# Attention, LoRA feed-forward and top-two mixture-of-experts over eight sequences

A Trainium2 kernel in raw Bass, and a series of changes to it. Each change is traced through the code, then its result is given.

The kernel pipelines eight sequences over nine rounds: round n runs the attention of sequence n beside the feed-forward and gate of sequence n - 1, and a routing phase and an expert phase over `TILES` tiles follow. A round is an opening list of products and then 35 steps, in which PE issues scores, one filler piece, probability-value (`pv`) products and transposes, while ACT and DVE empty the PSUM banks. `psum_plan` gives each PSUM tile of a round a bank and a use number k. `full[i]` counts fills of bank i and `free[i]` counts drains plus one initial increment by PE, and `rd.start` offsets both by the uses of earlier rounds. SP moves inputs and results, and Pool gathers and scatters token rows for the experts.

## The inputs

The reference program's inputs, by name, type and shape:

~~~text
x: float32 [8, 512, 256]
itok_B_0_7: int32 [8]
L0_cond_weight: float32 [8, 256, 256]
L0_cond_bias: float32 [8, 256]
L0_attn_W_Q: float32 [256, 256]
L0_attn_W_K: float32 [256, 256]
L0_attn_W_V: float32 [256, 256]
L0_attn_W_o: float32 [256, 256]
L0_cond2_wi: float32 [1024, 256]
L0_cond2_wo: float32 [256, 1024]
L0_cond2_common_wi_a: float32 [16, 256]
L0_cond2_common_wi_b: float32 [1024, 16]
L0_cond2_common_wo_a: float32 [16, 1024]
L0_cond2_common_wo_b: float32 [256, 16]
L0_cond2_experts_wi_a: float32 [8, 16, 256]
L0_cond2_experts_wi_b: float32 [8, 1024, 16]
L0_cond2_experts_wo_a: float32 [8, 16, 1024]
L0_cond2_experts_wo_b: float32 [8, 256, 16]
L0_ffn_w1: float32 [8, 256, 512]
L0_ffn_b1: float32 [8, 512]
L0_ffn_w2: float32 [8, 512, 512]
L0_ffn_b2: float32 [8, 512]
L0_ffn_w3: float32 [8, 512, 256]
L0_ffn_b3: float32 [8, 256]
L0_ffn_gate_w: float32 [256, 8]
L0_ffn_gate_b: float32 [8]
~~~

## The kernel

This version passes the check below. Parts that the changes do not touch are left out, as marked.

~~~python
from contextlib import ExitStack
import concourse.bass as bass
from concourse import mybir
F32 = mybir.dt.float32
F32R = mybir.dt.float32r
BF16 = mybir.dt.bfloat16
I32 = mybir.dt.int32
U32 = mybir.dt.uint32
ALU = mybir.AluOpType
ACT = mybir.ActivationFunctionType
AX = mybir.AxisListType
P = 128
B, S, D = 8, 512, 256
KD = D // P
TB = S // P
HEADS, DH = 16, 16
STRIP = 64
HC = HEADS * STRIP // P
PART = 32
F = 1024
KF = F // P
R = 16
LORA = D + F + F + D
NE = 8
H = 512
KH = H // P
NT = B * TB
ROW = D + NE
AHEAD = 4
HIT_GROUP = NT // 4
TILES = (2 * B * S + NE * (P - 1)) // P
TW = TILES + TILES % 2
ROUTE_REST = 3072
BIG = 1.0e30
PV_BANK = 6
UNITS = TB * HEADS
PAIR = 2
T_LAG, PV_LAG = 1, 2
INV_LAG, RT_LAG, NORM_LAG = 1, 2, 3
STEPS = UNITS // PAIR + NORM_LAG
def units_at(step):
    def units(n):
        return range(PAIR * n, PAIR * n + PAIR) if 0 <= PAIR * n < UNITS else ()
    def tile(n):
        per = HEADS // PAIR
        return n // per if 0 <= n < UNITS // PAIR and n % per == per - 1 else None
    return (units(step), units(step - T_LAG), units(step - PV_LAG),
            tile(step - INV_LAG), tile(step - RT_LAG), tile(step - NORM_LAG))
HID_EARLY = 2
H_PIECES = 4
FILLERS = ([(("hid", j), k) for j in range(HID_EARLY, KF) for k in range(KD)] +
           [(("h", t), piece) for t in range(TB) for piece in range(H_PIECES)] +
           [(("x1", t2), 0) for t2 in range(TB // 2)] + [(("ht", k), 0) for k in range(KD)] +
           [(None, 0), (("gate", 0), 0), (("softmax", 0), 0)])
def filler_at(step):
    return FILLERS[step] if step < len(FILLERS) else (None, 0)
def opening(attends, feeds):
    strips = [[(w, g) for w in ("qs", "ks")] for g in range(HC)]
    qk = [("q", 0), ("k", 0), ("q", 1), ("k", 1)]
    order = [("cond", o) for o in range(KD)]
    for n in range(2 * KD):
        order += [("fold_i", n), qk[n]]
    dense = [("v", 0), ("v", 1), ("x1t", 0), ("x1t", 1)]
    for n in range(4):
        order += [dense[n], ("fold_o", n)] + strips[n]
    for j in range(HID_EARLY):
        order += [("hid", j)] + strips[4 + 2 * j] + strips[5 + 2 * j]
    ours = ("cond", "q", "k", "v", "qs", "ks")
    return [n for n in order if (attends if n[0] in ours else feeds)]
def psum_plan(attends, feeds):
    rings = {"linear": [0, 1, 2, 3, 7], "score": [0, 1, 2], "filler": [3, 7], "t": [4, 5],
             "pv": [PV_BANK]}
    if not attends:
        rings["filler"] = rings["linear"]
    turn = dict.fromkeys(rings, 0)
    uses = [0] * 8
    plan = {}
    def take(name, kind):
        bank = rings[kind][turn[kind] % len(rings[kind])]
        turn[kind] += 1
        plan[name] = (bank, uses[bank])
        uses[bank] += 1
    for name in opening(attends, feeds):
        take(name, "linear")
    for step in range(STEPS):
        ss, ts, pvs, _, rt, _ = units_at(step) if attends else ((), (), (), None, None, None)
        for s in ss:
            take(("s", s), "score")
        name, piece = filler_at(step)
        if feeds and name is not None and piece == 0 and name[0] != "softmax":
            take(name, "filler")
        for pv in pvs:
            if pv % HEADS == 0:
                take(("pv", pv // HEADS), "pv")
        for t in ts:
            take(("t", t), "t")
        if rt is not None:
            take(("rt", rt), "t")
    return plan, uses
assert len(FILLERS) <= STEPS
class Round:
    first_plan, first_uses = psum_plan(True, False)
    full_plan, full_uses = psum_plan(True, True)
    last_plan, last_uses = psum_plan(False, True)
    def __init__(self, b):
        first = isinstance(b, int) and b == 0
        last = isinstance(b, int) and b == B
        self.opening = opening(not last, not first)
        self.n = b
        self.b = None if last else b
        self.p = None if first else b - 1
        self.plan = Round.first_plan if first else Round.last_plan if last else Round.full_plan
    def start(self, i, more=0):
        if isinstance(self.n, int) and self.n == 0:
            return more
        return self.n * Round.full_uses[i] + (Round.first_uses[i] - Round.full_uses[i] + more)
    @staticmethod
    def total(i):
        return Round.first_uses[i] + (B - 1) * Round.full_uses[i] + Round.last_uses[i]
def build_kernel(nc, xT, x_cond_w, x_cond_b, itok, wq, wk, wv, wo, wi_t, wo_t, lora_c, lora_e,
                 gate_w, gate_b, w1, w2, w3, b1, b2, b3, ident, maskd, tri, sel, iota_r, iota_t,
                 tok, thr, out):
    hrows = nc.dram_tensor("hrows", [B * S, ROW], F32, kind="Internal").ap()
# ... lines 124 to 126 left out
    with outer:
        def sb(name, shape, dt, ctx=outer):
            return ctx.enter_context(nc.sbuf_tensor(name, shape, dt))
        def sem(name):
            return outer.enter_context(nc.semaphore(name))
        bank = [outer.enter_context(nc.psum_tensor(f"bank{i}", [P, 512], F32)) for i in range(8)]
# ... lines 133 to 288 left out
        N_CONST, N_MID, N_RC = 6, 7, 5
        BX, BT1, BT2, BL1, BL2, BL3 = 0, 1, 2, 3, 4, 5
        block = outer.enter_context(nc.Block())
        def filled(eng, name, rd):
            i, k = rd.plan[name]
            eng.wait_ge(full[i], rd.start(i, k + 1))
        def drained(eng, name, rd):
            i, k = rd.plan[name]
            eng.wait_ge(free[i], rd.start(i, k + 2))
        def vacant(eng, name, rd, after=()):
            least = {rd.plan[name][0]: rd.plan[name][1] + 1}
            for other in after:
                i, k = rd.plan[other]
                least[i] = max(least.get(i, 0), k + 2)
            for i, v in least.items():
                eng.wait_ge(free[i], rd.start(i, v))
        def at(name, rd):
            return bank[rd.plan[name][0]]
        def done(ins, name, rd):
            ins.then_inc(full[rd.plan[name][0]], 1)
        def taken(ins, name, rd):
            ins.then_inc(free[rd.plan[name][0]], 1)
        FOLDS = 2 * KD + KF // 2
        def fold_index(n):
            return n[1] + (2 * KD if n[0] == "fold_o" else 0)
        def on_act(t):
            return t % 4 == 3
        before_b = [Round.total(i) for i in range(8)]
        PRE_BANK, ID_BANK = 0, 1
        b_uses = [1, 1] + [0] * (8 - 2)
        before_c = [before_b[i] + b_uses[i] for i in range(8)]
        @block.sync
        def _(sp):
            sp.dma_start(itok_sb[:, :], itok).then_inc(s_itok, 16)
            sp.dma_start(wq_raw[:, :, :], wq).then_inc(s_const, 16)
            sp.wait_ge(s_itok, 16)
            def expert_of(b):
                return sp.value_load(itok_sb[0:1, bass.ds(b, 1)], min_val=0, max_val=NE - 1)
            def load_in(b, e):
                sp.dma_start(x_in[:, :, :], xT[bass.ds(b, 1), :, :, :].rearrange("o p k t -> (o p) k t")
                             ).then_inc(s_in, 16)
                sp.dma_start(wc_sb[:, :, :], x_cond_w[bass.ds(e, 1), :, :, :].rearrange("o p k t -> (o p) k t")
                             ).then_inc(s_in, 16)
                sp.dma_start(bc_sb[:, :], x_cond_b[bass.ds(e, 1), :, :].rearrange("o p k -> (o p) k")
                             ).then_inc(s_in, 16)
            def load_lora(e):
                for r, c in ((R, 0), (3 * R, D + F)):
                    sp.dma_start(lora[r:r + R, :], lora_e[bass.ds(e, 1), :, c:c + D + F].rearrange("o r n -> (o r) n")
                                 ).then_inc(s_lora, 16)
            def load_res(b):
                sp.dma_start(x_res[:, :, :], xT[bass.ds(b, 1), :, :, :].rearrange("o p k t -> (o p) k t")
                             ).then_inc(s_xres, 16)
            def value(rd, name, more):
                i, k = rd.plan[name]
                v = rd.start(i, k + more)
                return v if isinstance(v, int) else sp.snap(v)
            def wait_for(rd, sems, names, values):
                for name, v in zip(names, values):
                    sp.wait_ge(sems[rd.plan[name][0]], v)
                    sp.sem_inc(s_tick, 1)
            conds = [("cond", o) for o in range(KD)]
# ... lines 350 to 352 left out
            def turn(rd, last=False):
                if rd.b is not None:
                    if not last:
                        b1_ = rd.b + 1 if isinstance(rd.b, int) else sp.snap(rd.b + 1)
                        e_next = expert_of(b1_)
                        v_read = value(rd, conds[-1], 1)
                        v_cond = [value(rd, n, 2) for n in conds]
                    if rd.p is not None:
                        e = expert_of(rd.b)
                if rd.p is not None:
                    p = rd.p if isinstance(rd.p, int) else sp.snap(rd.p)
                    v_hdone = rd.p + 1 if isinstance(rd.p, int) else rd.b
                    v_x1t = [value(rd, n, 2) for n in x1ts]
                    v_fold = [value(rd, n, 1) for n in folds]
                    v_x1 = [value(rd, n, 2) for n in x1s]
                if rd.b is not None and not last:
                    wait_for(rd, full, conds[-1:], [v_read])
                    wait_for(rd, free, conds, v_cond)
                    load_in(b1_, e_next)
                if rd.p is not None:
                    if rd.b is not None:
                        wait_for(rd, free, x1ts, v_x1t)
                        load_res(rd.b)
                        wait_for(rd, full, folds, v_fold)
                        load_lora(e)
                    wait_for(rd, free, x1s, v_x1)
                    sp.dma_start(out[bass.ds(p, 1), :, :].rearrange("o (t p) d -> p (o t) d", p=P),
                                 x1_sb[:, :, :]).then_inc(s_x1out, 16)
                    sp.wait_ge(s_hdone, v_hdone)
                    sp.sem_inc(s_tick, 1)
                    sp.dma_start(hrows[bass.ds(p * S, S), :].rearrange("(t p) d -> p t d", p=P),
                                 h_sb[:, :, :]).then_inc(s_hout, 16)
# ... lines 385 to 387 left out
            sp.dma_start(wv_sb[:, :, :], wv).then_inc(s_const, 16)
            sp.dma_start(id_f[:, :], ident).then_inc(s_const, 16)
            sp.dma_start(mask_f[:, :], maskd).then_inc(s_const, 16)
            sp.dma_start(sel_f[:, :, :], sel).then_inc(s_const, 16)
# ... lines 392 to 409 left out
            for i in range(8):
                sp.wait_ge(full[i], Round(B).start(i))
                sp.wait_ge(free[i], Round(B).start(i) + 1)
            for e in range(NE):
                sp.dma_start(w2_sb[:, e, :, :], w2[e]).then_inc(s_w2, 16)
# ... lines 415 to 417 left out
            for i in range(8):
                sp.wait_ge(full[i], before_b[i])
                sp.wait_ge(free[i], before_b[i] + 1)
            for e in range(NE):
                sp.dma_start(w1_sb[:, e, :, :], w1[e]).then_inc(s_w1, 16)
# ... lines 423 to 429 left out
        def _(pe):
            for i in range(8):
                pe.sem_inc(free[i], 1)
            def mm(*a, **k):
                return nc.tensor.matmul(*a, **k)
            def product(rd, n, piece=None):
# ... lines 436 to 439 left out
                def dst():
                    return at(n, rd)
# ... lines 442 to 454 left out
                elif what == "v":
                    vacant(pe, n, rd)
                    for u in range(2):
                        t = 2 * m + u
# ... lines 459 to 461 left out
                elif what in ("qs", "ks"):
                    c, r = m // 4, PART * (m % 4)
                    slot = 0 if what == "qs" else 2
                    vacant(pe, n, rd, [(what[0], c)])
                    for u in range(2):
                        ins = mm(dst()[:, :], sel_sb[r:r + PART, slot + u, :], parts[r:r + PART, c, slot + u, :],
                                 start=(u == 0), stop=(u == 1))
                elif what == "fold_i":
                    if m == 0:
                        pe.wait_ge(s_lora, p * 32 + 32)
                    k, fh = m // 2, m % 2
                    vacant(pe, n, rd)
                    ins = mm(dst()[:, :], lora[0:2 * R, k * P:(k + 1) * P], lora[0:2 * R, D + fh * 512:D + (fh + 1) * 512],
                             start=True, stop=True)
                elif what == "fold_o":
                    vacant(pe, n, rd)
                    for u in range(2):
                        j = 2 * m + u
                        ins = mm(dst()[:, u * D:(u + 1) * D], lora[2 * R:4 * R, j * P:(j + 1) * P],
                                 lora[2 * R:4 * R, F:F + D], start=True, stop=True)
                elif what == "x1t":
                    if m == 0:
                        pe.wait_ge(free[PV_BANK], rd.start(PV_BANK, 1))
                    vacant(pe, n, rd)
                    for k in range(KD):
                        ins = mm(dst()[:, :], wo_sb[:, k, m * P:(m + 1) * P], ot_sb[:, k, :],
                                 start=(k == 0), stop=(k == KD - 1))
                elif what == "hid":
                    if piece in (None, 0):
                        vacant(pe, n, rd, ([("fold_i", n4) for n4 in range(2 * KD)] +
                                           [("x1t", o) for o in range(KD)]) if m == 0 else ())
                    if m == 0:
                        pe.wait_ge(s_x_low, p * KD + KD)
                    for k in range(KD) if piece is None else (piece,):
                        cols = slice(m * P, (m + 1) * P)
                        for w, x in ((wi_high, x_high), (wi_high, x_low), (wi_low, x_high)):
                            ins = mm(dst()[:, :], w[:, k, cols], x[:, k, :], start=(k == 0 and w is wi_high and x is x_high),
                                     stop=(k == KD - 1 and w is wi_low))
                    if piece not in (None, KD - 1):
                        return
                elif what == "h":
                    if piece == 0:
                        vacant(pe, n, rd, ([("fold_o", n4) for n4 in range(KF // 2)] +
                                           [("hid", j) for j in range(KF)]) if m == 0 else ())
                    per = KF // H_PIECES
# ... lines 507 to 514 left out
                elif what == "ht":
                    vacant(pe, n, rd, [("h", t) for t in range(TB)] if m == 0 else ())
                    for t in range(TB):
                        ins = nc.tensor.transpose(dst()[:, t * P:(t + 1) * P], h_sb[:, t, m * P:(m + 1) * P],
                                                  id_f[:, :])
# ... lines 520 to 525 left out
                else:
                    vacant(pe, n, rd)
                    for u in range(2):
                        t = 2 * m + u
                        for k in range(KD):
                            ins = nc.tensor.transpose(dst()[:, u * D + k * P:u * D + (k + 1) * P],
                                                      x1t[:, k, t * P:(t + 1) * P], id_f[:, :])
                done(ins, n, rd)
            def turn(rd):
                b, p = rd.b, rd.p
                for n in rd.opening:
                    product(rd, n)
                values = [("v", t2) for t2 in range(TB // 2)] + [(w, g) for g in range(HC) for w in ("qs", "ks")]
                for step in range(STEPS):
                    n_fill, piece = filler_at(step) if p is not None else (None, 0)
                    if b is None:
                        if n_fill is not None:
                            product(rd, n_fill, piece)
                        continue
                    ss, ts, pvs, _, rt, _ = units_at(step)
                    for s in ss:
                        w = (s // HEADS + 1) * P
                        vacant(pe, ("s", s), rd, values if s == 0 else ())
                        mm(at(("s", s), rd)[:, w - P:w], id_b[:, :], mask_b[:, :], start=True, stop=False,
                           skip_group_check=True)
                    for s in ss:
                        i, h = divmod(s, HEADS)
                        g, r = h // 2, STRIP * (h % 2)
                        n = ("s", s)
                        w = (i + 1) * P
                        done(mm(at(n, rd)[:, 0:w], q_sb[r:r + STRIP, g, i * P:(i + 1) * P],
                                k_sb[r:r + STRIP, g, 0:w], start=False, stop=True,
                                skip_group_check=True), n, rd)
                    if n_fill is not None:
                        product(rd, n_fill, piece)
                    for pv in pvs:
                        i, h = divmod(pv, HEADS)
                        n = ("pv", i)
                        if h == 0:
                            vacant(pe, n, rd, [("t", pv)])
                        else:
                            drained(pe, ("t", pv), rd)
                        r, col = PART * (h % 8 // 2), P * (h // 8)
                        for kb in range(i + 1):
                            ins = mm(at(n, rd)[r:r + PART, col:col + P],
                                     v_sb[:, kb, h // 2, h % 2, :, :].rearrange("p a d -> p (a d)"),
                                     probs_t[:, pv % 4, kb * P:(kb + 1) * P],
                                     start=(h % 2 == 0 and kb == 0), stop=(h % 2 == 1 and kb == i))
                        if h == HEADS - 1:
                            done(ins, n, rd)
                    for t in ts:
                        n = ("t", t)
                        vacant(pe, n, rd, [("s", t)])
                        for kb in range(t // HEADS + 1):
                            ins = nc.tensor.transpose(at(n, rd)[:, kb * P:(kb + 1) * P],
                                                      probs[:, t % 4, kb * P:(kb + 1) * P], id_f[:, :])
                        done(ins, n, rd)
                    if rt is not None:
                        n = ("rt", rt)
                        pe.wait_ge(s_rrep, b * TB + (rt + 1))
                        vacant(pe, n, rd)
                        for k in range(KD):
                            ins = nc.tensor.transpose(at(n, rd)[:, k * P:(k + 1) * P],
                                                      rrep[:, k * P:(k + 1) * P], id_f[:, :])
                        done(ins, n, rd)
            pe.wait_ge(s_const, 16 * N_CONST)
            pe.wait_ge(s_idb, 1)
# ... lines 593 to 600 left out
            pe.wait_ge(s_rconst, 16 * N_RC)
            pe.wait_ge(free[PRE_BANK], before_b[PRE_BANK] + 1)
            mm(bank[PRE_BANK][:, 0:NT * NE], tri_sb[:, :], hots[:, :, :].rearrange("p t e -> p (t e)"),
               start=True, stop=False, skip_group_check=True)
# ... lines 605 to 609 left out
            ins.then_inc(full[PRE_BANK], 1)
            pe.wait_ge(free[ID_BANK], before_b[ID_BANK] + 1)
            for n in range(2 * NT // HIT_GROUP):
                pe.wait_ge(s_hit_r, n + 1)
# ... lines 614 to 621 left out
            def experts(j):
                pe.load(e_regs, etab[0:1, bass.ds(max(j, 0), 1) if isinstance(j, int) else bass.ds(j, 1), :]
                         .rearrange("p o d -> p (o d)"))
                e = [pe.snap(reg, min_val=0, max_val=NE - 1) for reg in e_regs]
                return [None] * -j + e if isinstance(j, int) and j < 0 else e
            def up(i, j):
                return before_c[i] + 1 + j
            def x_trans(j):
                pe.wait_ge(s_xg, 16 * j + 16)
                pe.wait_ge(free[BX], up(BX, j))
                for k in range(KD):
                    ins = nc.tensor.transpose(bank[BX][:, k * P:(k + 1) * P], xg[:, k * P:(k + 1) * P], id_f[:, :])
                ins.then_inc(full[BX], 1)
            def layer1(j, e):
                pe.wait_ge(free[BX], up(BX, j) + 1)
                for k in range(KD):
                    ins = mm(bank[BL1][:, :], xgt[:, k, :],
                             w1_sb[:, bass.ds(e, 1), k, :].rearrange("p o n -> p (o n)"),
                             start=(k == 0), stop=(k == KD - 1))
                ins.then_inc(full[BL1], 1)
            def g_trans(j, g, s_g, bt):
                pe.wait_ge(s_g, j + 1)
                pe.wait_ge(free[bt], up(bt, j))
                for k in range(KH):
                    ins = nc.tensor.transpose(bank[bt][:, k * P:(k + 1) * P], g[:, k * P:(k + 1) * P], id_f[:, :])
                ins.then_inc(full[bt], 1)
            def layer2(j, e, half):
                if half == 0:
                    pe.wait_ge(free[BT1], up(BT1, j) + 1)
                for k in range(2 * half, 2 * half + 2):
                    ins = mm(bank[BL2][:, :], g1t[:, k, :],
# ... lines 653 to 656 left out
            def layer3(j, e):
                pe.wait_ge(free[BT2], up(BT2, j) + 1)
                pe.wait_ge(free[BL3], up(BL3, j))
                for k in range(KH):
                    ins = mm(bank[BL3][:, 0:D], g2t[:, k, :],
# ... lines 662 to 690 left out
        def _(act):
# ... lines 692 to 696 left out
            act.sem_inc(s_x1out, 1)
            def take(rd, n, piece=None):
                what, m = n
                b, p = rd.b, rd.p
                if what == "cond":
                    if m == 0:
                        act.wait_ge(s_in, b * 48 + 48)
                    filled(act, n, rd)
                    ins = nc.scalar.activation(cond[:, m, :], at(n, rd)[:, :], ACT.Identity, bias=bc_sb[:, m:m + 1])
                elif what in ("q", "k"):
                    filled(act, n, rd)
                    nc.scalar.copy(parts[:, m, 0 if what == "q" else 2, :], at(n, rd)[:, :]).then_inc(s_hi, 1)
                    return
                elif what == "v":
                    filled(act, n, rd)
                    v_ps = at(n, rd)[:, :].rearrange("p (t s e d) -> p t s e d", t=2, e=2, d=DH)
                    nc.scalar.copy(v_sb[:, 2 * m:2 * m + 2, :, 0, 0, :], v_ps[:, :, :, 0, :])
                    ins = nc.scalar.copy(v_sb[:, 2 * m:2 * m + 2, :, 1, 1, :], v_ps[:, :, :, 1, :])
                elif what == "qs":
                    filled(act, n, rd)
                    ins = nc.scalar.copy(q_sb[:, m, :], at(n, rd)[:, :])
                elif what == "x1t":
                    drained(act, n, rd)
                    nc.scalar.copy(x_high[:, m, :], x1t[:, m, :]).then_inc(s_x_high, 1)
                    return
                elif what in ("fold_i", "fold_o"):
                    act.wait_ge(s_eff, p * FOLDS + (fold_index(n) + 1))
                    if what == "fold_i":
                        dst = wi_high[:, m // 2, m % 2 * 512:(m % 2 + 1) * 512]
                    else:
                        dst = wf_high[:, 2 * m:2 * m + 2, :].rearrange("p j d -> p (j d)")
                    nc.scalar.copy(dst, at(n, rd)[:, :]).then_inc(s_eff_high, 1)
                    return
                elif what == "hid" and piece in (None, KD - 1):
                    filled(act, n, rd)
                    nc.scalar.activation(hid_high[:, m, :], at(n, rd)[:, :], ACT.Relu).then_inc(s_hid_high, 1)
                    return
                elif what == "ht" and m == 1:
                    filled(act, n, rd)
                    ins = nc.scalar.copy(ht_sb[:, 1, :], at(n, rd)[:, :])
                elif what == "gate":
                    act.wait_ge(s_gneg, p + 1)
                    nc.scalar.activation(gexp[:, :, :], gexp[:, :, :], ACT.Exp).then_inc(s_gexp, 1)
                    return
                elif what == "x1":
                    if m == 0:
                        act.wait_ge(s_x1out, p * 16 + 1)
                    filled(act, n, rd)
                    ins = nc.scalar.copy(x1_sb[:, 2 * m:2 * m + 2, :].rearrange("p t d -> p (t d)"), at(n, rd)[:, :])
                else:
                    return
                taken(ins, n, rd)
            def turn(rd):
                b, p = rd.b, rd.p
                for n in rd.opening:
                    take(rd, n)
                for step in range(STEPS):
                    n_fill, piece = filler_at(step) if p is not None else (None, 0)
                    if b is None:
                        if n_fill is not None:
                            take(rd, n_fill, piece)
                        continue
                    ss, ts, _, _, rt, _ = units_at(step)
                    for s in ss:
                        i, h = divmod(s, HEADS)
                        n = ("s", s)
                        act.wait_ge(s_max, b * UNITS + (s + 1))
                        if h == 0 and i >= 2:
                            act.wait_ge(s_rrep, b * TB + (i - 1))
                        taken(nc.scalar.activation(probs[:, s % 4, 0:(i + 1) * P], at(n, rd)[:, 0:(i + 1) * P], ACT.Exp,
                                                   bias=nmax[:, s % 8:s % 8 + 1], accum_out=rsum[:, i % 2, h:h + 1]),
                              n, rd)
                    if n_fill is not None:
                        take(rd, n_fill, piece)
                    for t in ts:
                        if on_act(t):
                            n = ("t", t)
                            w = (t // HEADS + 1) * P
                            filled(act, n, rd)
                            taken(nc.scalar.copy(probs_t[:, t % 4, 0:w], at(n, rd)[:, 0:w]), n, rd)
                    if rt is not None:
                        n = ("rt", rt)
                        filled(act, n, rd)
                        if rt > 0:
                            drained(act, ("pv", rt - 1), rd)
                        taken(nc.scalar.copy(rt_sb[:, :], at(n, rd)[:, 0:D]), n, rd)
# ... lines 783 to 786 left out
            def gelu(j, z, g, s_z, s_g):
                act.wait_ge(s_z, j + 1)
                nc.scalar.activation(g[:, :], z[:, :], ACT.Gelu).then_inc(s_g, 1)
            def step(j, has):
                if has(2):
                    gelu(j + 2, z1, g1, s_z1, s_g1)
                if has(1):
                    gelu(j + 1, z2, g2, s_z2, s_g2)
# ... lines 795 to 801 left out
        def _(dve):
            V = nc.vector
            dve.wait_ge(s_const, 16 * N_CONST)
            V.tensor_scalar(wq_raw[:, :, :].rearrange("p k n -> p (k n)"), wq_raw[:, :, :].rearrange("p k n -> p (k n)"),
                            DH ** -0.5, None, ALU.mult).then_inc(s_prep, 1)
            dve.sem_inc(s_hout, 1)
            def low_part(rd, n):
# ... lines 809 to 814 left out
                elif what in ("fold_i", "fold_o"):
# ... lines 816 to 821 left out
                    taken(V.scalar_tensor_tensor(low, high.bitcast(F32), -1.0, at(n, rd)[:, :], ALU.mult, ALU.add),
                          n, rd)
            def take(rd, n, piece=None):
                what, m = n
                b, p = rd.b, rd.p
# ... lines 827 to 872 left out
                elif what == "softmax":
# ... lines 874 to 877 left out
                    dve.wait_ge(s_gchain, p * 3 + 3)
                    V.tensor_tensor(h_sb[:, :, D:ROW], gexp[:, :, :], ginv[:, :].unsqueeze(2).to_broadcast([P, TB, NE]),
                                    ALU.mult).then_inc(s_hdone, 1)
                    return
                else:
                    return
                taken(ins, n, rd)
            def turn(rd):
                b, p = rd.b, rd.p
                for before, n in zip([None] + rd.opening, rd.opening + [None]):
                    if n is not None:
                        take(rd, n)
                    if before is not None:
                        low_part(rd, before)
                for step in range(STEPS):
                    n_fill, piece = filler_at(step) if p is not None else (None, 0)
                    if b is None:
                        if n_fill is not None:
                            take(rd, n_fill, piece)
                        continue
                    ss, ts, _, inv, _, norm = units_at(step)
                    for s in ss:
                        n = ("s", s)
                        filled(dve, n, rd)
                        V.tensor_reduce(nmax[:, s % 8:s % 8 + 1], at(n, rd)[:, 0:(s // HEADS + 1) * P], AX.X, ALU.max,
                                        negate=True).then_inc(s_max, 1)
                    if norm is not None:
                        n = ("pv", norm)
                        drained(dve, ("rt", norm), rd)
                        filled(dve, n, rd)
                        taken(V.tensor_tensor(ot_sb[:, :, norm * P:(norm + 1) * P],
                                              at(n, rd)[:, 0:D].rearrange("p (k t) -> p k t", k=KD),
                                              rt_sb[:, :].rearrange("p (k t) -> p k t", k=KD), ALU.mult), n, rd)
                    for t in ts:
                        if not on_act(t):
                            n = ("t", t)
                            w = (t // HEADS + 1) * P
                            filled(dve, n, rd)
                            taken(V.tensor_copy(probs_t[:, t % 4, 0:w], at(n, rd)[:, 0:w]), n, rd)
                    if n_fill is not None:
                        take(rd, n_fill, piece)
                    if inv is not None:
                        drained(dve, ("s", inv * HEADS + HEADS - 1), rd)
                        V.reciprocal(rinv[:, :], rsum[:, inv % 2, :]).then_inc(s_chain, 1)
                        dve.wait_ge(s_chain, b * TB + (inv + 1))
                        V.tensor_copy(rrep[:, :].rearrange("p (h d) -> p h d", d=DH),
                                      rinv[:, :].unsqueeze(2).to_broadcast([P, HEADS, DH])).then_inc(s_rrep, 1)
            turn(Round(0))
            dve.wait_ge(s_mid, 16 * N_MID)
            with dve.Fori(1, B) as b:
                turn(Round(b))
            turn(Round(B))
            links = [0]
            def link(ins):
                links[0] += 1
                ins.then_inc(s_rchain, 1)
                dve.wait_ge(s_rchain, links[0])
            def over_e(ap):
                return ap.unsqueeze(2).to_broadcast([P, NT, NE])
            for i in range(8):
                dve.wait_ge(full[i], before_b[i])
                dve.wait_ge(free[i], before_b[i] + 1)
            dve.wait_ge(s_rconst, 16 * N_RC)
            link(V.memset(ones_b[:, :], 1.0))
            link(V.tensor_copy(tri_sb[:, :], tri_f[:, :]))
            link(V.memset(etab[:, :, :], 0))
            link(V.memset(tbase[:, :], 0.0))
            for c in range(2):
                src = logits if c == 0 else lg2
                link(V.tensor_reduce(m1[:, :], src[:, :, :], AX.X, ALU.max))
                link(V.tensor_tensor(rk[:, :, :], src[:, :, :], over_e(m1[:, :]), ALU.is_equal))
                link(V.tensor_tensor(rk[:, :, :], rk[:, :, :],
                                     thr_sb[:, 2 * NT:2 * NT + NE].unsqueeze(1).to_broadcast([P, NT, NE]), ALU.mult))
                link(V.tensor_reduce(m1[:, :], rk[:, :, :], AX.X, ALU.max))
                link(V.tensor_tensor(hot[c][:, :, :], rk[:, :, :], over_e(m1[:, :]), ALU.is_equal))
                if c == 0:
                    link(V.scalar_tensor_tensor(lg2[:, :, :].rearrange("p t e -> p (t e)"),
                                                hot[0][:, :, :].rearrange("p t e -> p (t e)"), -BIG,
                                                logits[:, :, :].rearrange("p t e -> p (t e)"), ALU.mult, ALU.add))
            V.tensor_tensor(hots[:, :, :], hot[0][:, :, :], hot[1][:, :, :], ALU.add).then_inc(s_ohot, 1)
            dve.wait_ge(full[PRE_BANK], before_b[PRE_BANK] + 1)
# ... lines 959 to 964 left out
            V.scalar_tensor_tensor(pre[:, :, :], tbase[:, 0:NE].unsqueeze(1).to_broadcast([P, NT, NE]), float(P),
                                   bank[PRE_BANK][:, 0:NT * NE].rearrange("p (t e) -> p t e", e=NE),
                                   ALU.mult, ALU.add).then_inc(free[PRE_BANK], 1)
            dve.wait_ge(free[PRE_BANK], before_b[PRE_BANK] + 2)
            for c in range(2):
                link(V.tensor_tensor(rk[:, :, :], hot[c][:, :, :], pre[:, :, :], ALU.mult))
# ... lines 971 to 991 left out
            dve.wait_ge(s_hitu, 2 * NT // HIT_GROUP)
            V.tensor_copy(ids_g[:, :], bank[ID_BANK][:, 0:TILES]).then_inc(free[ID_BANK], 1)
            dve.wait_ge(free[ID_BANK], before_b[ID_BANK] + 2)
            link(V.tensor_scalar(ids_f[:, :], ids_g[:, :], -1.0, 0.0, ALU.add, ALU.max))
            link(V.tensor_copy(gather_id[:, :], ids_f[:, :]))
# ... lines 997 to 1002 left out
            def experts(j):
                dve.load(e_regs, etab[0:1, bass.ds(max(j, 0), 1) if isinstance(j, int) else bass.ds(j, 1), :]
                         .rearrange("p o d -> p (o d)"))
                e = [dve.snap(reg, min_val=0, max_val=NE - 1) for reg in e_regs]
                return [None] * -j + e if isinstance(j, int) and j < 0 else e
            def up(i, j):
                return before_c[i] + 1 + j
            def fl(i, j):
                return before_b[i] + (1 if i == PRE_BANK else 0) + 1 + j
            def x_evac(j, e):
                dve.wait_ge(s_xg, 16 * j + 16)
                V.tensor_copy(wsel[:, bass.ds(j, 1)], xg[:, bass.ds(e + D, 1)]).then_inc(s_wsel, 1)
                dve.wait_ge(full[BX], fl(BX, j))
                V.tensor_copy(xgt[:, :, :].rearrange("p k t -> p (k t)"), bank[BX][:, 0:D]).then_inc(free[BX], 1)
            def add_bias(j, e, bl, z, bias, s_z):
                dve.wait_ge(full[bl], fl(bl, j))
                V.tensor_tensor(z[:, :], bank[bl][:, :], bias[:, bass.ds(e, 1), :].rearrange("p o n -> p (o n)"),
                                ALU.add).then_inc(s_z, 1)
            def t_evac(j, bt, gt):
                dve.wait_ge(full[bt], fl(bt, j))
                V.tensor_copy(gt[:, :, :].rearrange("p k t -> p (k t)"), bank[bt][:, :]).then_inc(free[bt], 1)
            def first(d):
                return True
            def step(j, has):
# ... lines 1027 to 1029 left out
                if has(0):
                    t_evac(j, BT2, g2t)
                    dve.wait_ge(full[BL3], fl(BL3, j))
                    V.tensor_tensor(y0[:, :], bank[BL3][:, 0:D], b3_sb[:, bass.ds(e[0], 1), :].rearrange("p o n -> p (o n)"),
                                    ALU.add).then_inc(free[BL3], 1)
                    dve.wait_ge(free[BL3], up(BL3, j) + 1)
                    if has is not first:
                        dve.wait_ge(s_add, 16 * j)
                    V.tensor_scalar(y_sb[:, :], y0[:, :], wsel[:, bass.ds(j, 1)], None, ALU.mult).then_inc(s_y, 1)
                if has(3):
                    x_evac(j + 3, e[3])
# ... lines 1041 to 1052 left out
        def _(pool):
            nc.gpsimd.memset(v_sb[:, :, :, :, :, :].rearrange("p t s e a d -> p (t s e a d)"), 0.0).then_inc(s_vzero, 1)
            pool.wait_ge(s_route, 1)
            pool.wait_ge(s_hout, 16 * B + 1)
            pool.wait_ge(s_x1out, 16 * B + 1)
            def gather(j, vj1):
                nc.gpsimd.tensor_copy(gid[:, :], gather_id[:, bass.ds(j, 1)]).then_inc(s_gid, 1)
                pool.wait_ge(s_gid, vj1)
                pool.sem_inc(s_tick, 1)
                nc.gpsimd.indirect_dma_start(
                    xg[:, :], None, hrows, bass.IndirectOffsetOnAxis(ap=gid[:, 0:1], axis=0),
                    bounds_check=B * S - 1, oob_is_err=False).then_inc(s_xg, 16)
            def scatter(j, vj1):
                nc.gpsimd.tensor_copy(sid[:, :], scatter_id[:, bass.ds(j, 1)]).then_inc(s_sid, 1)
                pool.wait_ge(s_sid, vj1)
                pool.wait_ge(s_y, vj1)
                pool.sem_inc(s_tick, 1)
                nc.gpsimd.indirect_dma_start(
                    out_rows, bass.IndirectOffsetOnAxis(ap=sid[:, 0:1], axis=0), y_sb[:, :], None,
                    bounds_check=B * S - 1, oob_is_err=False, compute_op=ALU.add).then_inc(s_add, 16)
            def xg_free(v_bank, v_sel):
                pool.wait_ge(full[BX], v_bank)
                pool.sem_inc(s_tick, 1)
                pool.wait_ge(s_wsel, v_sel)
                pool.sem_inc(s_tick, 1)
            filled_x = before_b[BX] + b_uses[BX]
            gather(0, 1)
            for j in range(3):
                xg_free(filled_x + j + 1, j + 1)
                gather(j + 1, j + 2)
            scatter(0, 1)
            xg_free(filled_x + 4, 4)
            gather(4, 5)
            with pool.Fori(1, TILES - 4) as j:
                v_added, v_j1, v_j4, v_j5 = (pool.snap(v) for v in (16 * j, j + 1, j + 4, j + 5))
                v_bx = pool.snap(j + (filled_x + 4))
                pool.wait_ge(s_add, v_added)
                scatter(j, v_j1)
                xg_free(v_bx, v_j4)
                gather(v_j4, v_j5)
            for j in range(TILES - 4, TILES):
                pool.wait_ge(s_add, 16 * j)
                scatter(j, j + 1)
_OUTS = [((B, S, D), "float32")]
def kernel(**inputs):
# ... lines 1098 to 1101 left out
    def chunked(w):
        n, k, m = w.shape
        return w.reshape(n, k // P, P, m).transpose(0, 2, 1, 3)
    def get(name):
        return _np.asarray(inputs[name])
    def lora_rows(wi_a, wi_b, wo_a, wo_b):
        return _np.concatenate([wi_a, wi_b.swapaxes(-1, -2), wo_a, wo_b.swapaxes(-1, -2)], axis=-1)
    iota = _np.arange(P, dtype=_np.float32)
    data = {
# ... lines 1111 to 1133 left out
        "sel": _np.stack([_np.tile(_np.kron(_np.eye(2), _np.kron(rows, _np.eye(DH))), (P // PART, 1))
                          for rows in ([[1, 0, 1, 0]], [[0, 1, 0, 1]], [[1, 1, 0, 0]], [[0, 0, 1, 1]])],
                         axis=1).astype(_np.float32),
        "iota_r": _np.tile(iota, (P, 1)),
        "iota_t": _np.tile(_np.arange(TW, dtype=_np.float32), (P, 1)),
        "tok": (_np.arange(NT)[None, :] * P + _np.arange(P)[:, None] + 1).astype(_np.float32),
        "thr": _np.tile(_np.concatenate([_np.arange(2 * NT) * P, NE - _np.arange(NE)]).astype(_np.float32), (P, 1)),
# ... lines 1141 to 1143 left out
    for name, a in data.items():
        a = _np.ascontiguousarray(a)
        arrays[f"in_{name}"] = a
        args.append(nc.dram_tensor(f"in_{name}", a.shape, _mybir.dt.from_np(a.dtype), kind="ExternalInput").ap())
    for i, (shape, dtype) in enumerate(_OUTS):
        dt = _mybir.dt.from_np(_np.dtype(dtype))
        args.append(nc.dram_tensor(f"out_{i}", shape, dt, kind="ExternalOutput").ap())
# ... lines 1151 to 1154 left out
~~~

## The check

Each version is built for the chip and then run in the instruction-level simulator with its race detector on. The run must end, and the outputs must be finite and agree with the reference within bounds. A version can fail by a data race (a PSUM bank conflict among them), a semaphore race, a deadlock, NaN or inf, wrong values, a read of memory that it has not written, or a refusal by the build. The simulator fills memory that was never written with NaN and refuses most reads of bytes that still belong to an earlier tile.

## Change 1, to the kernel above

~~~diff
--- before.py
+++ after.py
@@ -481,7 +481,8 @@
                                  lora[2 * R:4 * R, F:F + D], start=True, stop=True)
                 elif what == "x1t":
                     if m == 0:
-                        pe.wait_ge(free[PV_BANK], rd.start(PV_BANK, 1))
+                        for i in (6, 7):
+                            pe.wait_ge(free[i], rd.start(i, 1))
                     vacant(pe, n, rd)
                     for k in range(KD):
                         ins = mm(dst()[:, :], wo_sb[:, k, m * P:(m + 1) * P], ot_sb[:, k, :],
~~~

Before the first `x1t` product, PE now waits on `free[6]` and `free[7]` at the round's start count, where it waited on `free[PV_BANK]` alone. Two things are to be checked: whether the drains that raise `free[7]` to `rd.start(7, 1)` all come without PE work issued after this wait, and whether the waits still cover every `norm` write of `ot_sb` that `x1t` reads.

`vacant(pe, n, rd)` waits for `free[i]` at `rd.start(i, k + 1)`, where k is the planned use of bank i. In a full round the `linear` ring `[0, 1, 2, 3, 7]` gives bank 7 first to the fifth opening product, `("fold_i", 1)`, with k = 0, and `("x1t", 0)` is the nineteenth. In the last round the fifth product is `("fold_o", 0)`, and `("x1t", 0)` is the seventh. PE has therefore already passed a wait for `free[7]` at `rd.start(7, 1)` when it comes to the new one. The added wait asks for the same count later in the same stream, so it needs no further drain and makes PE wait for nothing new. Round 0 has no `x1t`.

`norm` writes one block of P columns of `ot_sb` four times a round. Its `taken` raises `free[6]`, because the `"pv"` ring holds bank 6 alone. The loop over `(6, 7)` still waits for `rd.start(6, 1)`, which in round n is 4n + 1: the initial 1 and four completed `norm` writes for each earlier round. All of `ot_sb` is written before PE reads it.

Verdict: it passes the check.

Result: the version passed the check.

## Change 2, to the kernel above

~~~diff
--- before.py
+++ after.py
@@ -556,6 +556,21 @@
                         done(mm(at(n, rd)[:, 0:w], q_sb[r:r + STRIP, g, i * P:(i + 1) * P],
                                 k_sb[r:r + STRIP, g, 0:w], start=False, stop=True,
                                 skip_group_check=True), n, rd)
+                    for t in ts:
+                        n = ("t", t)
+                        vacant(pe, n, rd, [("s", t)])
+                        for kb in range(t // HEADS + 1):
+                            ins = nc.tensor.transpose(at(n, rd)[:, kb * P:(kb + 1) * P],
+                                                      probs[:, t % 4, kb * P:(kb + 1) * P], id_f[:, :])
+                        done(ins, n, rd)
+                    if rt is not None:
+                        n = ("rt", rt)
+                        pe.wait_ge(s_rrep, b * TB + (rt + 1))
+                        vacant(pe, n, rd)
+                        for k in range(KD):
+                            ins = nc.tensor.transpose(at(n, rd)[:, k * P:(k + 1) * P],
+                                                      rrep[:, k * P:(k + 1) * P], id_f[:, :])
+                        done(ins, n, rd)
                     if n_fill is not None:
                         product(rd, n_fill, piece)
                     for pv in pvs:
~~~

The PE `turn` gains a copy of the `ts` and `rt` transpose blocks ahead of the filler product, and the existing blocks after the `pvs` loop stay. Two things are to be checked: whether `full[4]` and `full[5]` rise once for each use that `psum_plan` counts, and whether every transpose into those banks is ordered against the ACT and DVE copies that read them.

`take(("t", t), "t")` runs once per unit, so unit 0 is use 0 of bank 4 and unit 1 is use 0 of bank 5. PE now runs `done` twice for each, and step 1 of round 0 leaves `full[4]` at 2 for one planned use. DVE's `filled` for unit 0 needs 1, which the first transpose supplies.

In that step the filler is `None` and `pvs` is empty, so the second block follows the first directly. Its `vacant` for unit 0 asks `free[4]` for 1, which PE's own initial `sem_inc` gave. Its wait on `("s", 0)` was met in the first block. PE thus rewrites bank 4 without waiting for DVE, while `V.tensor_copy(probs_t[:, t % 4, 0:w], ...)` reads it. The Trainium skill's PSUM page says that a PE write and a VectorE read in one bank and quadrant at the same time collide without arbitration, so equal values do not help.

The surplus count is a second fault: unit 2, use 1 of bank 4, may be read before it is transposed. That arises only in step 2, so the race of step 1 is met first.

Verdict: it fails with a data race.

Result: the version failed with a data race.

~~~text
PsumBankConflict: PSUM bank conflict (core 0): DVE READ(bank4) and the earlier PE WRITE(bank4) both use PSUM bank 4, partitions 0-31, and nothing orders them: the earlier instruction is PE instruction #63 and engine DVE is only synchronized with PE instructions through #61. Two engines may not access one 2048-byte PSUM bank within the same 32-partition quadrant at the same time, reads included and whether or not their bytes overlap (here partitions 0-127 on PE and 0-127 on DVE): the bank is one single-ported RAM per partition and the hardware does not arbitrate. On trn2 the NEFF runs to completion and NRT reports TRAINIUM_NC_ERROR_TYPE_PSUM_COLLISION (NRT_EXEC_COMPLETED_WITH_ERR, code 1004), a colliding read can return corrupted data and a colliding Activation or DVE write is mostly dropped; measured for every pairing of a PE write, an Activation read or write and a DVE read or write in one block, clean across quadrants and across banks. Order the two with a semaphore wait, or put them on different banks. (neuron-cc's scheduler fences such pairs, in a pass concourse does not run; Tile serializes the accesses to each PSUM bank.)
[cut]
~~~

## Change 3, on top of change 1

~~~diff
--- before.py
+++ after.py
@@ -32,7 +32,6 @@
 TW = TILES + TILES % 2
 ROUTE_REST = 3072
 BIG = 1.0e30
-PV_BANK = 6
 UNITS = TB * HEADS
 PAIR = 2
 T_LAG, PV_LAG = 1, 2
@@ -68,8 +67,7 @@
     ours = ("cond", "q", "k", "v", "qs", "ks")
     return [n for n in order if (attends if n[0] in ours else feeds)]
 def psum_plan(attends, feeds):
-    rings = {"linear": [0, 1, 2, 3, 7], "score": [0, 1, 2], "filler": [3, 7], "t": [4, 5],
-             "pv": [PV_BANK]}
+    rings = {"linear": [0, 1, 2, 3], "score": [0, 1, 2], "filler": [3], "t": [4, 5]}
     if not attends:
         rings["filler"] = rings["linear"]
     turn = dict.fromkeys(rings, 0)
@@ -91,7 +89,9 @@
             take(name, "filler")
         for pv in pvs:
             if pv % HEADS == 0:
-                take(("pv", pv // HEADS), "pv")
+                bank = 6 + (pv // HEADS) % 2
+                plan[("pv", pv // HEADS)] = (bank, uses[bank])
+                uses[bank] += 1
         for t in ts:
             take(("t", t), "t")
         if rt is not None:
@@ -902,13 +902,6 @@
                         filled(dve, n, rd)
                         V.tensor_reduce(nmax[:, s % 8:s % 8 + 1], at(n, rd)[:, 0:(s // HEADS + 1) * P], AX.X, ALU.max,
                                         negate=True).then_inc(s_max, 1)
-                    if norm is not None:
-                        n = ("pv", norm)
-                        drained(dve, ("rt", norm), rd)
-                        filled(dve, n, rd)
-                        taken(V.tensor_tensor(ot_sb[:, :, norm * P:(norm + 1) * P],
-                                              at(n, rd)[:, 0:D].rearrange("p (k t) -> p k t", k=KD),
-                                              rt_sb[:, :].rearrange("p (k t) -> p k t", k=KD), ALU.mult), n, rd)
                     for t in ts:
                         if not on_act(t):
                             n = ("t", t)
@@ -923,6 +916,13 @@
                         dve.wait_ge(s_chain, b * TB + (inv + 1))
                         V.tensor_copy(rrep[:, :].rearrange("p (h d) -> p h d", d=DH),
                                       rinv[:, :].unsqueeze(2).to_broadcast([P, HEADS, DH])).then_inc(s_rrep, 1)
+                    if norm is not None:
+                        n = ("pv", norm)
+                        drained(dve, ("rt", norm), rd)
+                        filled(dve, n, rd)
+                        taken(V.tensor_tensor(ot_sb[:, :, norm * P:(norm + 1) * P],
+                                              at(n, rd)[:, 0:D].rearrange("p (k t) -> p k t", k=KD),
+                                              rt_sb[:, :].rearrange("p (k t) -> p k t", k=KD), ALU.mult), n, rd)
             turn(Round(0))
             dve.wait_ge(s_mid, 16 * N_MID)
             with dve.Fori(1, B) as b:
~~~

The `pv` tiles now alternate between banks 6 and 7, the `linear` and `filler` rings give up bank 7, and DVE's `norm` block moves to the end of the step. Two things are to be checked: whether `x1t`'s waits on `free[6]` and `free[7]` cover all `ot_sb` writes, and whether nothing DVE awaits before `norm` needs PE work that itself awaits that `norm`.

Tile i of `pv` sits in bank 6 + i % 2, two tiles per bank in a round, and the `taken` of `norm` i raises that bank's `free`. In round n `rd.start(6, 1)` and `rd.start(7, 1)` are both 2n + 1: the initial 1 and every drain of the earlier rounds. Both waits stand before `("x1t", 0)`, so all four blocks of `ot_sb` are written when PE reads them.

`norm` i runs in step 10 + 8i. Ahead of it DVE awaits that step's scores, transposes and filler, then `("rt", i)` and `("pv", i)`, whose last PE work is issued in step 9 + 8i.

In step 10 + 8i PE opens tile i + 1 in the other bank. Its `vacant` needs `norm` i - 1, or `norm` 3 of the round before, and its `drained` waits concern `t` units copied a step earlier. The same bank's next tile opens in step 18 + 8i, or for i of 2 and 3 in the next round. In step 34 DVE has no scores or transposes, and PE meets `norm` 3 in the next round's opening. With the shorter rings a linear product waits for the one four places before it, while DVE's `low_part` looks only one place ahead, and a filler waits for the opening or for the filler before it, whose `take` comes in an earlier step. These waits all reach back to earlier work, and no circle closes.

Verdict: it passes the check.

Result: the version passed the check.

## Change 4, to the kernel above

~~~diff
--- before.py
+++ after.py
@@ -91,7 +91,9 @@
             take(name, "filler")
         for pv in pvs:
             if pv % HEADS == 0:
-                take(("pv", pv // HEADS), "pv")
+                bank = 6 + (pv // HEADS) % 2
+                plan[("pv", pv // HEADS)] = (bank, uses[bank])
+                uses[bank] += 1
         for t in ts:
             take(("t", t), "t")
         if rt is not None:
~~~

In `psum_plan` the `pv` tiles now alternate between banks 6 and 7, while the rings, `PV_BANK` and the waits stay as they were. Two things are to be checked: whether `x1t`'s wait on `free[PV_BANK]` covers every `norm` write of `ot_sb`, and whether no filler product on bank 7 waits for a `pv` tile whose matmuls PE issues later.

Bank 6 now holds tiles 0 and 2, so `free[PV_BANK]` counts only `norm` 0 and 2, while `norm` 1 and 3 raise `free[7]`. The fifth opening product, use 0 of bank 7, waits for `rd.start(7, 1)` before `x1t` is issued, so together the two waits cover `ot_sb`.

In the full plan bank 7 has seven opening uses, then `hid` 3, 5 and 7 as uses 7, 8 and 9, and `pv` tile 1 as use 10. In step 10 of round 1 PE issues piece 0 of `("hid", 7)` and returns before `done`; piece 1 belongs to step 11. `vacant` for `("pv", 1)` then needs `free[7]` at start + 11. Drained uses 0 to 8 and the initial 1 give start + 10. DVE stops at `filled` for `t` 18, ahead of its filler `take`. ACT skips `hid` at piece 0 and stops at `t` 19. PE issues both transposes after the `pvs` loop in which it stands, so nobody can move.

The second place fails too: `("h", 1)`, use 11, opens in step 16 and needs tile 1 drained, whose last matmul comes in step 17. Step 10 stops PE first.

Verdict: it deadlocks.

Result: the version deadlocked.

~~~text
DeadlockException: Deadlock detected!
simulate(): machine quiescent with 7 timeline(s) still parked — deadlock:
  Core 0: DVE waits for PE, PE waits for DVE.
  The program has branches, so an instruction said to be still to come may never run.
  Core 0: DVE is stuck at I-4726 (TensorCopy, kernel.py:918): bank5_filled (Sem105) is 43 and must be >= 44. PE I-1451 (Matmult, kernel.py:582) adds 1 on each pass of its loop, and PE is stuck in that loop at I-1676; 37 more instructions would add to it.
  Core 0: PE is stuck at I-1676 (EventSemaphore, just before kernel.py:436): bank7_drained (Sem115) is 16 and must be >= 17. DVE I-4462 (TensorScalarPtr, kernel.py:824) adds 1 on each pass of its loop, and DVE is stuck in that loop at I-4726; 20 more instructions would add to it.
[cut]
~~~
